# A change to a kernel

A Trainium2 kernel in raw Bass. Each change is traced through the code before it is run; then its result is given, and at the end why.

## The inputs

The reference program's inputs, by name, type and shape:

~~~text
x: float32 [8, 30, 30, 512]
L0_conv_w_q: float32 [512, 512]
L0_conv_b_q: float32 [512]
L0_conv_w_k: float32 [512, 512]
L0_conv_b_k: float32 [512]
L0_conv_w_v: float32 [512, 512]
L0_conv_b_v: float32 [512]
L0_conv_w_o: float32 [512, 512]
L0_conv_b_o: float32 [512]
L0_conv_dist_bias: float32 [60, 8]
L0_conv_dir_bias: float32 [16, 8]
L0_conv_ln1_g: float32 [512]
L0_conv_ln1_b: float32 [512]
L0_conv_w1: float32 [512, 2048]
L0_conv_b1: float32 [2048]
L0_conv_w2: float32 [2048, 512]
L0_conv_b2: float32 [512]
L0_conv_ln2_g: float32 [512]
L0_conv_ln2_b: float32 [512]
~~~

## The kernel

This version passes the check below. Parts that the changes do not touch are left out, as marked.

~~~python
from contextlib import ExitStack
import concourse.bass as bass
from concourse import mybir
F32 = mybir.dt.float32
F32R = mybir.dt.float32r
I32 = mybir.dt.int32
ALU = mybir.AluOpType
ACT = mybir.ActivationFunctionType
P = 128
IMAGES, GRID, D = 8, 30, 512
S = GRID * GRID
NH = 8
DK = D // NH
FF = 2048
KC = D // P
PAIRS = NH // 2
# ... lines 17 to 19 left out
ROWS = 4
TILE = ROWS * GRID
TILES = -(-GRID // ROWS)
LAST = S - (TILES - 1) * TILE
SPAD = TILES * TILE
HALF = S // 2
SHIFTS = GRID + ROWS * (TILES - 1) + 2
UROWS, UCOLS = SHIFTS + ROWS - 1, 2 * GRID - 1
WINDOW = SHIFTS * GRID
# ... lines 29 to 35 stand in the diff
        def sem(name):
            return ctx.enter_context(nc.semaphore(name))
        CH = 413
        NCH = UROWS * UCOLS // CH
        assert NCH * CH == UROWS * UCOLS
# ... lines 41 to 58 stand in the diff
            def _(sp):
# ... lines 60 to 89 stand in the diff
                    dve.wait_ge(u_ready, j + 1)
                    nc.vector.tensor_copy(u_sb[:, j * CH:(j + 1) * CH], u_ps[0:NH, j % 4, 0:CH]).then_inc(u_copied, 1)
                n = 0
                for i in range(2):
# ... lines 94 to 104 stand in the diff
                for j in range(NCH):
                    if j >= 4:
# ... lines 107 to 113 stand in the diff
        def ps(name):
# ... lines 115 to 155 stand in the diff
        turned = sem("turned")
# ... lines 157 to 181 stand in the diff
                for counted in from_one:
                    sp.sem_inc(counted, 1)
# ... lines 184 to 295 stand in the diff
                            if t == 0 and c is not None:
                                stage(b, 0, c)
                            if t == 0 and h:
# ... lines 299 to 321 stand in the diff
                    top = (SHIFTS - ROWS + 1 - ROWS * t) * GRID + GRID - 1
                    nc.vector.tensor_tensor_reduce(s1[0:TILE, :, 0:HALF], s1[0:TILE, :, 0:HALF], window(h, TILE, top),
                                                   1.0, -3e38, ALU.add, ALU.max, maxima[:, t:t + 1]).then_inc(maxed, 1)
                def spread_max(b, h):
                    dve.wait_ge(turned, b * NH + (h + 1))
                    a = s1[0:TILES, 0:1, 0:TILE].to_broadcast([TILES, TILES, TILE])
# ... lines 328 to 343 stand in the diff
                            first_max(b, 0, i)
# ... lines 345 to 353 stand in the diff
                                first_max(b, h + 1, before)
                            add_bias(b, h, t)
# ... lines 356 to 387 stand in the diff
                    mm.then_inc(v_ready, 1)
                    for i in between[1:]:
                        first_scores(b, 0, i)
                def first_scores(b, h, t):
# ... lines 392 to 398 stand in the diff
                        pe.wait_ge(maxed, b * STEPS + (TILES * h + t))
                    for n in range(2):
                        mm = nc.tensor.matmul(s1[0:TILE, n, 0:HALF], q_hi2[0:DK, s, t * TILE:(t + 1) * TILE],
                                              k_hilo[0:DK, s, n * HALF:(n + 1) * HALF], start=True, stop=True)
                    mm.then_inc(first_ready, 1)
                def turn_max(b, h):
                    pe.wait_ge(maxed, b * STEPS + TILES * (h + 1))
                    nc.tensor.matmul(s1[0:TILES, 0, 0:TILE], maxima[:, :], ident[:, :], start=True, stop=True)\
                      .then_inc(turned, 1)
                def scores(b, h, t):
                    s, m, i = h % 2, tile_rows(t), TILES * h + t
                    if t == 0:
                        pe.wait_ge(lo_split, b * NH + (h + 2))
                        pe.wait_ge(max_spread, b * NH + (h + 2))
# ... lines 413 to 419 stand in the diff
                                         start=True, stop=False)
                    for n in range(2):
                        q = slice(n * HALF, (n + 1) * HALF)
                        mm = nc.tensor.matmul(st[i % 2][0:m, n, 0:HALF], k_hi1[:, s, t * TILE:t * TILE + m], q_lom[:, s, q],
                                              start=False, stop=True)
# ... lines 425 to 444 stand in the diff
                        if t == TURN_V:
                            turn_max(b, 0)
# ... lines 447 to 453 stand in the diff
                                turn_max(b, h + 1)
                            if before is not N:
                                first_scores(b, h + 1, before)
# ... lines 457 to 462 left out
                            for u in range(2 if t == TILES - 1 else 1 if t and len(late) > PV_LAG else 0):
                                weigh_values(b, *late.pop(0), h + 1, between if not u else N)
                            if t == 1 and c is not None:
# ... lines 466 to 471 stand in the diff
TT = SUB * SUBS
NT = TOKENS // TT
NEWTON = 3
RSQRT_MAGIC = 0x5F3759DF
def feed_forward(nc, dram):
    with ExitStack() as ctx:
        def sb(name, shape, dt=F32):
            return ctx.enter_context(nc.sbuf_tensor(name, shape, dt))
        def ps(name, shape):
            return ctx.enter_context(nc.psum_tensor(name, shape, F32))
        def sem(name):
            return ctx.enter_context(nc.semaphore(name))
# ... lines 484 to 490 left out
        ident = sb("ident2", [SUB, SUB])
# ... lines 492 to 506 left out
        sums = sb("sums_sb", [P, NH * TOKENS // P])
# ... lines 508 to 523 left out
        x_landed = [sem("x_landed_even"), sem("x_landed_odd")]
# ... lines 525 to 559 left out
        with nc.Block() as block:
            @block.sync
            def _(sp):
                def load_context(t, c):
# ... lines 564 to 566 left out
                    sp.sem_inc(sp_passed, 1)
# ... lines 568 to 573 left out
                def load_x(t, u, e):
                    sp.wait_ge(out_stored[e], u * 16)
                    sp.dma_start(res[:, e], dram["x"][bass.ds(t * TT, TT), :].rearrange("(s p) n -> p s n", p=SUB))\
                      .then_inc(x_landed[e], 16)
                def load_weights(n):
                    name, to, begin, end = weights[n]
                    with sp.Fori(begin, end) as k:
                        sp.dma_start(to[1][:, bass.ds(k, 1)].rearrange("p a n -> p (a n)").bitcast(F32),
                                     dram[name][bass.ds(k * P, P), :]).then_inc(weights_landed[n], 16)
                def front(t, u, e):
                    sp.dma_start(sums[:, :], dram["sums"].rearrange("h (a n) -> (h a) n", a=P // NH)).then_inc(sums_landed, 16)
                    load_weights(0)
                    for row, name in ((bo_row, "b_o"), (g1_row, "ln1_g"), (be1_row, "ln1_b"), (g2_row, "ln2_g"),
                                      (be2_row, "ln2_b"), (b2_row, "b2")):
                        sp.dma_start(row[:, :], dram[name].to_broadcast([SUB, D])).then_inc(rows_landed, 16)
                    for col, name in ((b1_col, "b1"), (g1_col, "ln1_g_col"), (be1_col, "ln1_b_col")):
                        sp.dma_start(col[:, :], dram[name]).then_inc(rows_landed, 16)
# ... lines 591 to 619 left out
            def _(pool):
# ... lines 621 to 648 left out
                def first(t, u, e):
                    nc.gpsimd.memset(ident[:, :], 0.0).then_inc(ident_set, 1)
                    pool.wait_ge(ident_set, 1)
                    nc.gpsimd.affine_select(out=ident[:, :], in_=ident[:, :], compare_op=ALU.not_equal, fill=1.0,
                                            base=0, pattern=[[-1, SUB]], channel_multiplier=1).then_inc(ident_set, 1)
# ... lines 654 to 713 left out
            def _(dve):
# ... lines 715 to 748 left out
                def h_lower(t, f):
                    dve.wait_ge(h_hi, t * FC + (f + 1))
                    nc.vector.tensor_tensor(h_t[1][:, f % 2], g[:, f % 2], h_t[0][:, f % 2].bitcast(F32),
                                            ALU.subtract).then_inc(h_split, 1)
# ... lines 753 to 757 left out
                def weights_lower(n):
                    dve.wait_ge(weights_hi, n + 1)
                    _, to, begin, end = weights[n]
                    nc.vector.tensor_tensor(to[1][:, begin:end], to[1][:, begin:end].bitcast(F32),
                                            to[0][:, begin:end].bitcast(F32), ALU.subtract).then_inc(weights_lo, 1)
                def front(t, u, e):
                    dve.wait_ge(sums_landed, 16)
                    nc.vector.reciprocal(sums[:, :], sums[:, :]).then_inc(inverted, 1)
# ... lines 766 to 807 left out
            def _(pe):
                PASSES = ((0, 0), (0, 1), (1, 0))
                def project_out(t, e, s):
# ... lines 811 to 813 left out
                    for k in range(KC):
                        for x, w in PASSES:
                            mm = nc.tensor.matmul(z_ps[0:SUB, s, :], parts_t[e][x][:, k, s * SUB:(s + 1) * SUB], wo[w][:, k, :],
                                                  start=(k + x + w == 0), stop=(k == KC - 1 and x == 1))
                    mm.then_inc(z_ready, 1)
                def turn(t, e, c):
# ... lines 820 to 823 left out
                    for s in range(SUBS):
                        mm = nc.tensor.transpose(z_ps[:, c % SUBS, s * SUB:(s + 1) * SUB], res[:, e, s, c * P:(c + 1) * P],
                                                 ident[:, :])
                    mm.then_inc(turned, 1)
                def widen(t, e, f):
# ... lines 829 to 831 left out
                    for k in range(KC):
                        for x, w in ((0, 0), (1, 0), (0, 1)):
                            mm = nc.tensor.matmul(h_ps[:, f % 2, 0:TT], w1[w][:, k, f * P:(f + 1) * P], parts_t[e][x][:, k, :],
                                                  start=(k + x + w == 0), stop=(k == KC - 1 and w == 1))
                    mm.then_inc(h_ready, 1)
                def narrow(t, f, first_tile):
# ... lines 838 to 842 left out
                    for s in range(SUBS):
                        for x, w in PASSES:
                            mm = nc.tensor.matmul(y_ps[0:SUB, s, :], h_t[x][:, f % 2, s * SUB:(s + 1) * SUB], w2[w][:, f, :],
                                                  start=(f + x + w == 0), stop=(f == FC - 1 and x == 1))
                    mm.then_inc(y_step, 1)
# ... lines 848 to 854 left out
                def body(t, u, e, has_prev, has_next):
                    for f in range(FC):
# ... lines 857 to 863 left out
                        if OUT_AT <= f < OUT_AT + SUBS and has_next:
                            project_out(t + 1, 1 - e, f - OUT_AT)
                    narrow(t, FC - 1, not has_prev)
# ... lines 867 to 877 stand in the diff
    r, c = np.indices((UROWS, UCOLS))
    dh = (GRID + 1 - r).astype(np.float64)
    dw = (GRID - 1 - c).astype(np.float64)
# ... lines 881 to 887 left out
def kernel(**inputs):
# ... lines 889 to 904 left out
        arrays[name + "_col"] = columns(name)
    nc = bacc.Bacc("TRN2", target_bir_lowering=False, num_devices=1)
# ... lines 907 to 912 stand in the diff
    build(nc, dram)
    got = run_bass_kernel_spmd(nc, [arrays], core_ids=[0])
    return got.results[0]["out"].reshape(IMAGES, GRID, GRID, D)
~~~

## The check

Each version is built for the chip and then run in the instruction-level simulator with its race detector on. The run must end, and the outputs must be finite and agree with the reference within bounds. A version can fail by a data race, a semaphore race, a deadlock, NaN or inf, wrong values, a read of memory that it has not written, or a refusal by the build. The simulator fills memory that was never written with NaN and refuses most reads of bytes that still belong to an earlier tile.

## Change 1, to the kernel above

~~~diff
--- before.py
+++ after.py
@@ -29,7 +29,7 @@
 SCALE = DK ** -0.5
 def tile_rows(t):
     return TILE if t < TILES - 1 else LAST
-def prepare_tables(nc, dram, bias, wv_hi, wv_lo):
+def prepare(nc, dram, x_hi, x_lo, v_hi, k_hi1, q_hi2, ident, spread):
     with ExitStack() as ctx:
         def sb(name, shape, dt=F32):
             return ctx.enter_context(nc.sbuf_tensor(name, shape, dt))
@@ -41,18 +41,20 @@
         table = sb("table", [DISTS + DIRS, NH])
         onehot = sb("onehot", [DISTS + DIRS, UROWS * UCOLS])
         u_sb = sb("u_sb", [NH, UROWS * UCOLS])
-        raw = sb("raw", [P, 3, KC, D])
         qk_split = sb("qk_split", [P, PAIRS, 2, 2, KC, P], F32R)
+        wv_split = sb("wv_split", [P, 2, KC, D], F32R)
         u_ps = ctx.enter_context(nc.psum_tensor("u_ps", [P, 4, 512], F32))
         table_landed = sem("table_landed")
-        raw_landed = sem("raw_landed")
+        raw_landed = [sem("wq_landed"), sem("wk_landed"), sem("wv_landed")]
+        first_x_landed = sem("first_x_landed")
         u_ready = sem("u_ready")
         u_copied = sem("u_copied")
         skew_stored = sem("skew_stored")
-        bias_landed = sem("bias_landed")
+        x_hi_done = sem("first_x_hi")
         w_hi_done = sem("w_hi_done")
         w_lo_done = sem("w_lo_done")
-        qk_stored = sem("qk_stored")
+        split_stored = sem("split_stored")
+        constant_step = sem("constant_step")
         u_view = u_sb[:, :].rearrange("h (r c) -> h r c", c=UCOLS)
         with nc.Block() as block:
             @block.sync
@@ -60,30 +62,38 @@
                 sp.dma_start(table[0:DISTS, :], dram["dist_bias"]).then_inc(table_landed, 16)
                 sp.dma_start(table[DISTS:DISTS + DIRS, :], dram["dir_bias"]).then_inc(table_landed, 16)
                 sp.dma_start(onehot[:, :], dram["displacement_onehot"]).then_inc(table_landed, 16)
-                for i, name in enumerate(("w_q", "w_k", "w_v")):
-                    sp.dma_start(raw[:, i], dram[name].rearrange("(k p) n -> p k n", p=P)).then_inc(raw_landed, 16)
+                for i, name in enumerate(("w_q", "w_k")):
+                    for k in range(KC):
+                        sp.dma_start(qk_split[:, :, i, 1, k].bitcast(F32),
+                                     dram[name][k * P:(k + 1) * P, :].rearrange("p (c n) -> p c n", c=PAIRS))\
+                          .then_inc(raw_landed[i], 16)
+                sp.dma_start(wv_split[:, 1].bitcast(F32), dram["w_v"].rearrange("(k p) n -> p k n", p=P)).then_inc(raw_landed[2], 16)
+                with sp.Fori(0, KC) as k:
+                    sp.dma_start(x_lo[:, bass.ds(k, 1)].rearrange("p a n -> p (a n)").bitcast(F32),
+                                 dram["x_t"][bass.ds(k * P, P), 0:S]).then_inc(first_x_landed, 16)
                 sp.wait_ge(u_copied, NCH)
                 for w in range(GRID):
                     sp.dma_start(dram["skew"][:, w].rearrange("h (r c) -> h r c", c=GRID),
                                  u_view[:, :, GRID - 1 - w:2 * GRID - 1 - w]).then_inc(skew_stored, 16)
                 sp.wait_ge(skew_stored, 16 * GRID)
-                for a in range(ROWS):
-                    o = (ROWS - 1 - a) * GRID
-                    sp.dma_start(bias[a * GRID:(a + 1) * GRID, :, :],
-                                 dram["skew"][:, :, o:o + WINDOW].rearrange("h w n -> w h n")).then_inc(bias_landed, 16)
-                sp.wait_ge(bias_landed, 16 * ROWS)
             @block.scalar
             def _(act):
-                act.wait_ge(raw_landed, 48)
                 for i in range(2):
+                    act.wait_ge(raw_landed[i], 16 * KC)
                     for c in range(PAIRS):
-                        nc.scalar.activation(qk_split[:, c, i, 0], raw[:, i, :, c * P:(c + 1) * P],
+                        nc.scalar.activation(qk_split[:, c, i, 0], qk_split[:, c, i, 1].bitcast(F32),
                                              ACT.Copy).then_inc(w_hi_done, 1)
-                nc.scalar.activation(wv_hi[:, :, :], raw[:, 2], ACT.Copy).then_inc(w_hi_done, 1)
-                act.wait_ge(w_lo_done, 2 * PAIRS)
+                act.wait_ge(raw_landed[2], 16)
+                nc.scalar.activation(wv_split[:, 0], wv_split[:, 1].bitcast(F32), ACT.Copy).then_inc(w_hi_done, 1)
+                act.wait_ge(first_x_landed, 16 * KC)
+                for k in range(KC):
+                    nc.scalar.activation(x_hi[:, k], x_lo[:, k].bitcast(F32), ACT.Copy).then_inc(x_hi_done, 1)
+                act.wait_ge(w_lo_done, 2 * PAIRS + 1)
                 act.dma_start(dram["qk_weights"].rearrange("c p n -> p c n"),
-                              qk_split[:, :, :, :, :, :].rearrange("p c i s k n -> p c (i s k n)").bitcast(F32)).then_inc(qk_stored, 16)
-                act.wait_ge(qk_stored, 16)
+                              qk_split[:, :, :, :, :, :].rearrange("p c i s k n -> p c (i s k n)").bitcast(F32)).then_inc(split_stored, 16)
+                act.dma_start(dram["v_weights"], wv_split[:, :, :, :].rearrange("p s k n -> p (s k n)").bitcast(F32))\
+                   .then_inc(split_stored, 16)
+                act.wait_ge(split_stored, 32)
             @block.vector
             def _(dve):
                 for j in range(NCH):
@@ -94,11 +104,32 @@
                     for c in range(PAIRS):
                         n += 1
                         dve.wait_ge(w_hi_done, n)
-                        nc.vector.tensor_tensor(qk_split[:, c, i, 1], raw[:, i, :, c * P:(c + 1) * P],
+                        nc.vector.tensor_tensor(qk_split[:, c, i, 1], qk_split[:, c, i, 1].bitcast(F32),
                                                 qk_split[:, c, i, 0].bitcast(F32), ALU.subtract).then_inc(w_lo_done, 1)
                 dve.wait_ge(w_hi_done, n + 1)
-                nc.vector.tensor_tensor(wv_lo[:, :, :], raw[:, 2], wv_hi[:, :, :].bitcast(F32),
+                nc.vector.tensor_tensor(wv_split[:, 1], wv_split[:, 1].bitcast(F32), wv_split[:, 0].bitcast(F32),
                                         ALU.subtract).then_inc(w_lo_done, 1)
+                for k in range(KC):
+                    dve.wait_ge(x_hi_done, k + 1)
+                    nc.vector.tensor_tensor(x_lo[:, k], x_lo[:, k].bitcast(F32), x_hi[:, k].bitcast(F32), ALU.subtract)
+            @block.gpsimd
+            def _(pool):
+                nc.gpsimd.memset(ident[:, :], 0.0).then_inc(constant_step, 1)
+                nc.gpsimd.memset(spread[:, :, :], -1.0).then_inc(constant_step, 1)
+                pool.wait_ge(constant_step, 2)
+                nc.gpsimd.affine_select(out=ident[:, :], in_=ident[:, :], compare_op=ALU.not_equal, fill=1.0,
+                                        base=0, pattern=[[-1, TILE]], channel_multiplier=1).then_inc(constant_step, 1)
+                flat = spread[:, :, :].rearrange("p a n -> p (a n)")
+                nc.gpsimd.affine_select(out=flat, in_=flat, compare_op=ALU.is_ge, fill=0.0, base=0,
+                                        pattern=[[1, SPAD]], channel_multiplier=-TILE).then_inc(constant_step, 1)
+                pool.wait_ge(constant_step, 4)
+                nc.gpsimd.affine_select(out=flat, in_=flat, compare_op=ALU.is_ge, fill=0.0, base=TILE - 1,
+                                        pattern=[[-1, SPAD]], channel_multiplier=TILE)
+                for t in range(TILES):
+                    nc.gpsimd.memset(v_hi[:, t, :, DK:DK + 1].bitcast(F32), 1.0)
+                nc.gpsimd.memset(q_hi2[:, :, S:SPAD].bitcast(F32), 0.0).then_inc(constant_step, 1)
+                pool.wait_ge(constant_step, 5)
+                nc.gpsimd.memset(k_hi1[DK:DK + TILES, :, :].bitcast(F32), 1.0)
             @block.tensor
             def _(pe):
                 pe.wait_ge(table_landed, 48)
@@ -107,7 +138,7 @@
                         pe.wait_ge(u_copied, j - 3)
                     nc.tensor.matmul(u_ps[0:NH, j % 4, 0:CH], table[:, :], onehot[:, j * CH:(j + 1) * CH],
                                      start=True, stop=True).then_inc(u_ready, 1)
-def attention(nc, dram, bias, wv_hi, wv_lo, images):
+def attention(nc, dram, images, x_hi, x_lo, v_hi, k_hi1, q_hi2, ident, spread):
     with ExitStack() as ctx:
         def sb(name, shape, dt=F32):
             return ctx.enter_context(nc.sbuf_tensor(name, shape, dt))
@@ -115,41 +146,40 @@
             return ctx.enter_context(nc.psum_tensor(name, [P, 2, 512], F32))
         def sem(name):
             return ctx.enter_context(nc.semaphore(name))
-        x_raw = sb("x_raw", [P, 2, S])
-        x_hi = sb("x_hi", [P, KC, S], F32R)
-        x_lo = sb("x_lo", [P, KC, S], F32R)
+        bias = sb("bias", [TILE, NH, WINDOW])
         w_qk = sb("w_qk", [P, 2, 2, KC, P], F32R)
-        v = sb("v", [TILE, TILES, PAIRS, 3, DK])
+        v_lo = sb("v_lo", [TILE, TILES, D], F32R)
         probs = sb("probs", [TILE, 3, S])
-        q_f = sb("q_f", [P, 2, S])
-        k_f = sb("k_f", [P, 2, S])
-        q_hi2 = sb("q_hi2", [P, 2, SPAD], F32R)
+        p_parts = sb("p_parts", [P, 6, S], F32R)
+        wv = p_parts[:, :, :].rearrange("p a n -> p (a n)")[:, 0:2 * KC * D]
+        q_f = sb("q_f", [P, S])
+        k_f = sb("k_f", [P, S])
         k_hilo = sb("k_hilo", [P, 2, S], F32R)
-        k_hi1 = sb("k_hi1", [DK + TILES, 2, S], F32R)
         q_lom = sb("q_lom", [DK + TILES, 2, SPAD], F32R)
-        ctx_sb = sb("ctx_sb", [P, 2, S])
+        ctx_sb = sb("ctx_sb", [DK + 1, S])
         maxima = sb("maxima", [TILE, TILES])
         b_qk = sb("b_qk", [P, 2, PAIRS])
         bv = sb("bv", [TILE, D])
-        ident = sb("ident", [TILE, TILE])
-        spread = sb("spread", [TILES, TILES, TILE])
         st = [ps("st0"), ps("st1")]
         s1 = ps("s1")
         ct = ps("ct")
-        x_landed = [sem("x_landed0"), sem("x_landed1")]
+        x_landed = sem("x_landed")
+        x_upper_done = sem("x_upper_done")
         x_split = sem("x_split")
         wqk_landed = sem("wqk_landed")
+        wv_landed = sem("wv_landed")
         small_landed = sem("small_landed")
-        constants_set = sem("constants_set")
+        bias_landed = sem("bias_landed")
         qk_ready = sem("qk_ready")
         qk_staged = sem("qk_staged")
         head_hi = sem("head_hi")
         hi_copied = sem("hi_copied")
+        q_lo_done = sem("q_lo_done")
         lo_split = sem("lo_split")
-        pool_step = sem("pool_step")
-        pool_passed = sem("pool_passed")
         v_ready = sem("v_ready")
         v_staged = sem("v_staged")
+        v_upper_done = sem("v_upper_done")
+        v_split = sem("v_split")
         first_ready = sem("first_ready")
         first_seen = sem("first_seen")
         maxed = sem("maxed")
@@ -157,25 +187,46 @@
         max_spread = sem("max_spread")
         scores_ready = sem("scores_ready")
         biased = sem("biased")
+        p_upper_done = sem("p_upper_done")
         exped = sem("exped")
+        split_by_pool = sem("split_by_pool")
+        split_by_dve = sem("split_by_dve")
         pv_done = sem("pv_done")
         ctx_copied = sem("ctx_copied")
-        ctx_stored = [sem("ctx_stored0"), sem("ctx_stored1")]
+        ctx_stored = sem("ctx_stored")
         STEPS = NH * TILES
         N = None
-        FIRST = {True: [(N, N, N), (N, N, N), (N, 0, N), (1, N, N), (2, N, 3), (4, N, 5), (6, N, 7), (N, N, N)],
+        FIRST = {True: [(N, N, N), (N, N, N), (N, N, N), (N, 0, 1), (2, N, 3), (4, N, 5), (6, N, 7), (N, N, N)],
                  False: [(N, N, N), (N, 0, N), (1, N, N), (2, N, 3), (4, N, N), (5, N, 6), (7, N, N), (N, N, N)]}
         FIRST_V = [[], [], [0, 1], [2, 3], [4, 5], [6, 7], [], []]
         TURN_V = 6
         PV_LAG = 2
+        DVE_TILES = (1, 4)
+        QK_LOWER_AT = 3
         def halves(a):
             return a.rearrange("p (t n) -> p t n", t=2)
         def window(h, rows, top):
             stop = top - S
             return halves(bias[0:rows, h, top:(stop if stop >= 0 else None):-1])
-        def stages_pair(h):
-            return h // 2 + 1 if h % 2 == 0 and h // 2 + 1 < PAIRS else None
-        from_one = [x_split, qk_ready, v_ready, lo_split, max_spread, scores_ready, biased, pv_done, ctx_copied, *ctx_stored]
+        def pair_after(h):
+            return (h + 1) // 2 if h % 2 and h + 1 < NH else None
+        def wait_split(eng, b, s):
+            t = s % TILES
+            mine = [u for u in range(TILES) if (u in DVE_TILES) == (t in DVE_TILES)]
+            count = s // TILES * len(mine) + mine.index(t) + 1
+            eng.wait_ge(split_by_dve if t in DVE_TILES else split_by_pool, b * (NH * len(mine)) + (count + 1))
+        def lower_probs(eng, ops, b, h, t):
+            s, m = TILES * h + t, tile_rows(t)
+            eng.wait_ge(exped, b * STEPS + (s + 1))
+            eng.wait_ge(pv_done, b * STEPS + (s - 1 if s >= 3 else 1))
+            ops.tensor_tensor(p_parts[0:m, 3 + s % 3], probs[0:m, s % 3], p_parts[0:m, s % 3].bitcast(F32), ALU.subtract)\
+               .then_inc(split_by_dve if t in DVE_TILES else split_by_pool, 1)
+        def each_image(eng, image):
+            with eng.Fori(0, images - 1) as b:
+                image(b, True)
+            image(images - 1, False)
+        from_one = [x_split, qk_ready, v_ready, lo_split, max_spread, scores_ready, biased, pv_done, ctx_copied,
+                    ctx_stored, split_by_dve, split_by_pool]
         with nc.Block() as block:
             @block.sync
             def _(sp):
@@ -184,112 +235,123 @@
         with nc.Block() as block:
             @block.sync
             def _(sp):
+                def load_pair(c):
+                    sp.dma_start(w_qk[:, :, :, :, :].rearrange("p i s k n -> p (i s k n)").bitcast(F32),
+                                 dram["qk_weights"][c]).then_inc(wqk_landed, 16)
+                def load_v_weights():
+                    sp.dma_start(wv.bitcast(F32), dram["v_weights"]).then_inc(wv_landed, 16)
                 sp.dma_start(b_qk[:, 0], dram["b_q"]).then_inc(small_landed, 16)
                 sp.dma_start(b_qk[:, 1], dram["b_k"]).then_inc(small_landed, 16)
                 sp.dma_start(bv[:, :], dram["b_v"].to_broadcast([TILE, D])).then_inc(small_landed, 16)
-                with sp.Fori(0, images) as b:
-                    for k in range(KC):
-                        if k >= 2:
-                            sp.wait_ge(x_split, b * KC + (k - 1 + 1))
-                        else:
-                            sp.wait_ge(x_split, b * KC + 1)
-                        sp.dma_start(x_raw[:, k % 2, :], dram["x_t"][k * P:(k + 1) * P, bass.ds(b * S, S)])\
-                          .then_inc(x_landed[k % 2], 16)
-                    for c in range(PAIRS):
+                with sp.Fori(0, 1):
+                    load_pair(0)
+                    load_v_weights()
+                for a in range(ROWS):
+                    o = (ROWS - 1 - a) * GRID
+                    sp.dma_start(bias[a * GRID:(a + 1) * GRID, :, :],
+                                 dram["skew"][:, :, o:o + WINDOW].rearrange("h w n -> w h n")).then_inc(bias_landed, 16)
+                def image(b, has_next):
+                    for c in range(1, PAIRS):
                         sp.wait_ge(qk_ready, b * (2 * PAIRS) + (2 * c + 1))
-                        sp.dma_start(w_qk[:, :, :, :, :].rearrange("p i s k n -> p (i s k n)").bitcast(F32),
-                                     dram["qk_weights"][c]).then_inc(wqk_landed, 16)
+                        load_pair(c)
+                    if has_next:
+                        sp.wait_ge(v_ready, b * TILES + (TILES + 1))
+                        sp.wait_ge(qk_ready, b * (2 * PAIRS) + (2 * PAIRS + 1))
+                        load_pair(0)
+                        with sp.Fori(0, KC) as k:
+                            sp.dma_start(x_lo[:, bass.ds(k, 1)].rearrange("p a n -> p (a n)").bitcast(F32),
+                                         dram["x_t"][bass.ds(k * P, P), bass.ds(b * S + S, S)]).then_inc(x_landed, 16)
+                        sp.wait_ge(pv_done, b * STEPS + (STEPS + 1))
+                        load_v_weights()
+                each_image(sp, image)
             @block.gpsimd
             def _(pool):
-                nc.gpsimd.memset(ident[:, :], 0.0).then_inc(pool_step, 1)
-                nc.gpsimd.memset(spread[:, :, :], -1.0).then_inc(pool_step, 1)
-                pool.wait_ge(pool_step, 2)
-                nc.gpsimd.affine_select(out=ident[:, :], in_=ident[:, :], compare_op=ALU.not_equal, fill=1.0,
-                                        base=0, pattern=[[-1, TILE]], channel_multiplier=1).then_inc(pool_step, 1)
-                flat = spread[:, :, :].rearrange("p a n -> p (a n)")
-                nc.gpsimd.affine_select(out=flat, in_=flat, compare_op=ALU.is_ge, fill=0.0, base=0,
-                                        pattern=[[1, SPAD]], channel_multiplier=-TILE).then_inc(pool_step, 1)
-                pool.wait_ge(pool_step, 4)
-                nc.gpsimd.affine_select(out=flat, in_=flat, compare_op=ALU.is_ge, fill=0.0, base=TILE - 1,
-                                        pattern=[[-1, SPAD]], channel_multiplier=TILE).then_inc(pool_step, 1)
-                for t in range(TILES):
-                    nc.gpsimd.memset(v[:, t, :, 1, :], 1.0).then_inc(pool_step, 1)
-                pool.wait_ge(pool_step, 5 + TILES)
-                nc.gpsimd.memset(q_hi2[:, :, S:SPAD].bitcast(F32), 0.0).then_inc(pool_step, 1)
-                pool.wait_ge(pool_step, 6 + TILES)
-                nc.gpsimd.memset(k_hi1[DK:DK + TILES, :, :].bitcast(F32), 1.0).then_inc(pool_step, 1)
-                pool.wait_ge(pool_step, 7 + TILES)
-                nc.gpsimd.engine_nop().then_inc(constants_set, 1)
-                base = 7 + TILES
-                per = KC + NH
-                with pool.Fori(0, images) as b:
-                    pool.wait_ge(qk_ready, b * (2 * PAIRS) + 1)
-                    pool.wait_ge(v_ready, b * TILES + 1)
-                    for k in range(KC):
-                        pool.wait_ge(x_landed[k % 2], (b * (KC // 2) + (k // 2 + 1)) * 16)
-                        pool.sem_inc(pool_passed, 1)
-                        nc.gpsimd.tensor_copy(x_hi[:, k], x_raw[:, k % 2]).then_inc(pool_step, 1)
-                        pool.wait_ge(pool_step, b * per + (base + k + 1))
-                        nc.gpsimd.tensor_tensor(x_lo[:, k], x_raw[:, k % 2], x_hi[:, k].bitcast(F32),
-                                                ALU.subtract).then_inc(x_split, 1)
-                        pool.wait_ge(x_split, b * KC + (k + 2))
+                def lower_qk(b, h):
+                    s, r = h % 2, DK * (h % 2)
+                    pool.wait_ge(hi_copied, b * NH + (h + 1))
+                    nc.gpsimd.tensor_tensor(q_lom[0:DK, s, 0:S], q_f[r:r + DK], q_hi2[r:r + DK, s, 0:S].bitcast(F32),
+                                            ALU.subtract).then_inc(q_lo_done, 1)
+                    pool.wait_ge(q_lo_done, b * NH + (h + 1))
+                    nc.gpsimd.tensor_tensor(k_hilo[DK:P, s], k_f[r:r + DK], k_hilo[r:r + DK, s].bitcast(F32),
+                                            ALU.subtract).then_inc(lo_split, 1)
+                    pool.wait_ge(lo_split, b * NH + (h + 2))
+                def lower_x(b, k):
+                    pool.wait_ge(x_upper_done, b * KC + (k + 1))
+                    nc.gpsimd.tensor_tensor(x_lo[:, k], x_lo[:, k].bitcast(F32), x_hi[:, k].bitcast(F32),
+                                            ALU.subtract).then_inc(x_split, 1)
+                    pool.wait_ge(x_split, b * KC + (k + 2))
+                def image(b, has_next):
+                    lower_qk(b, 0)
                     for h in range(NH):
-                        s, j, r = h % 2, (h // 2) % 2, DK * (h % 2)
-                        pool.wait_ge(hi_copied, b * NH + (h + 1))
-                        nc.gpsimd.tensor_tensor(q_lom[0:DK, s, 0:S], q_f[r:r + DK, j], q_hi2[r:r + DK, s, 0:S].bitcast(F32),
-                                                ALU.subtract).then_inc(pool_step, 1)
-                        pool.wait_ge(pool_step, b * per + (base + KC + h + 1))
-                        nc.gpsimd.tensor_tensor(k_hilo[DK:P, s], k_f[r:r + DK, j], k_hilo[r:r + DK, s].bitcast(F32),
-                                                ALU.subtract).then_inc(lo_split, 1)
-                        pool.wait_ge(lo_split, b * NH + (h + 2))
+                        for t in range(TILES):
+                            if t not in DVE_TILES:
+                                lower_probs(pool, nc.gpsimd, b, h, t)
+                                wait_split(pool, b, TILES * h + t)
+                            if t == QK_LOWER_AT and h + 1 < NH:
+                                lower_qk(b, h + 1)
+                            if has_next and h == NH - 1 and t < KC:
+                                lower_x(b, t)
+                each_image(pool, image)
             @block.scalar
             def _(act):
                 def stage(b, i, c):
                     act.wait_ge(qk_ready, b * (2 * PAIRS) + (2 * c + i + 2))
-                    act.wait_ge(lo_split, b * NH + (1 + (2 * (c - 1) if c >= 2 else 0)))
-                    out = halves(q_f[:, c % 2, S - 1::-1]) if i == 0 else halves(k_f[:, c % 2, :])
-                    nc.scalar.activation(out, s1[:, :, 0:HALF], ACT.Identity, bias=b_qk[:, i, c:c + 1],
+                    act.wait_ge(lo_split, b * NH + (2 * c + 1))
+                    src = st[0] if c == 0 and i == 1 else s1
+                    out = halves(q_f[:, S - 1::-1]) if i == 0 else halves(k_f[:, :])
+                    nc.scalar.activation(out, src[:, :, 0:HALF], ACT.Identity, bias=b_qk[:, i, c:c + 1],
                                          scale=SCALE if i == 0 else 1.0).then_inc(qk_staged, 1)
                 def upper(b, h, part):
-                    s, j, r = h % 2, (h // 2) % 2, DK * (h % 2)
+                    s, r = h % 2, DK * (h % 2)
                     if part == 0:
                         act.wait_ge(qk_staged, b * (2 * PAIRS) + (2 * (h // 2) + 2))
                         act.wait_ge(scores_ready, b * STEPS + (1 + (TILES * (h - 1) if h else 0)))
-                        nc.scalar.activation(q_hi2[0:DK, s, 0:S], q_f[r:r + DK, j], ACT.Copy)
-                        nc.scalar.activation(k_hilo[0:DK, s], k_f[r:r + DK, j], ACT.Copy).then_inc(head_hi, 1)
+                        nc.scalar.activation(q_hi2[0:DK, s, 0:S], q_f[r:r + DK], ACT.Copy)
+                        nc.scalar.activation(k_hilo[0:DK, s], k_f[r:r + DK], ACT.Copy).then_inc(head_hi, 1)
                     else:
-                        nc.scalar.activation(q_hi2[DK:P, s, 0:S], q_f[r:r + DK, j], ACT.Copy)
+                        nc.scalar.activation(q_hi2[DK:P, s, 0:S], q_f[r:r + DK], ACT.Copy)
                         if r:
-                            nc.scalar.activation(k_hilo[DK:P, s], k_f[r:r + DK, j], ACT.Copy)
-                        nc.scalar.activation(k_hi1[0:DK, s], k_f[r:r + DK, j], ACT.Copy).then_inc(hi_copied, 1)
+                            nc.scalar.activation(k_hilo[DK:P, s], k_f[r:r + DK], ACT.Copy)
+                        nc.scalar.activation(k_hi1[0:DK, s], k_f[r:r + DK], ACT.Copy).then_inc(hi_copied, 1)
+                def upper_v(b, t):
+                    act.wait_ge(v_staged, b * TILES + (t + 1))
+                    m = tile_rows(t)
+                    nc.scalar.activation(v_hi[0:m, t, :, 0:DK], probs[0:m, t % 3, 0:D].rearrange("p (h n) -> p h n", n=DK),
+                                         ACT.Copy).then_inc(v_upper_done, 1)
+                def upper_x(b, k):
+                    act.wait_ge(x_landed, b * (KC * 16) + KC * 16)
+                    nc.scalar.activation(x_hi[:, k], x_lo[:, k].bitcast(F32), ACT.Copy).then_inc(x_upper_done, 1)
                 def exponentials(b, h, t):
-                    act.wait_ge(biased, b * STEPS + (TILES * h + t + 2))
-                    a = probs[0:tile_rows(t), (TILES * h + t) % 3, :]
+                    s, m = TILES * h + t, tile_rows(t)
+                    act.wait_ge(biased, b * STEPS + (s + 2))
+                    if s < 3:
+                        act.wait_ge(v_ready, b * TILES + (TILES + 1))
+                    else:
+                        act.wait_ge(pv_done, b * STEPS + (s - 1))
+                    a = probs[0:m, s % 3]
+                    nc.scalar.activation(p_parts[0:m, s % 3], a, ACT.Exp).then_inc(p_upper_done, 1)
                     nc.scalar.activation(a, a, ACT.Exp).then_inc(exped, 1)
                 def take_context(b, h):
                     act.wait_ge(pv_done, b * STEPS + (TILES * (h + 1) + 1))
-                    act.wait_ge(ctx_stored[h % 2], b * (PAIRS * 32) + (h // 2 * 32 + 1))
-                    nc.scalar.activation(halves(ctx_sb[:, h % 2, S - 1::-1]), ct[:, :, 0:HALF],
-                                         ACT.Copy).then_inc(ctx_copied, 1)
+                    act.wait_ge(ctx_stored, b * (NH * 32) + (h * 32 + 1))
+                    nc.scalar.activation(halves(ctx_sb[:, S - 1::-1]), ct[0:DK + 1, :, 0:HALF], ACT.Copy).then_inc(ctx_copied, 1)
                 def store_context(b, h):
-                    r = DK * (h % 2)
                     act.wait_ge(ctx_copied, b * NH + (h + 2))
-                    act.dma_start(dram["ctx"][h * DK:(h + 1) * DK, bass.ds(b * S, S)], ctx_sb[r:r + DK, h % 2, :])\
-                       .then_inc(ctx_stored[h % 2], 16)
-                    act.dma_start(dram["sums"][h:h + 1, bass.ds(b * S, S)], ctx_sb[DK - r:DK - r + 1, h % 2, :])\
-                       .then_inc(ctx_stored[h % 2], 16)
-                act.wait_ge(constants_set, 1)
+                    act.dma_start(dram["ctx"][h * DK:(h + 1) * DK, bass.ds(b * S, S)], ctx_sb[0:DK, :]).then_inc(ctx_stored, 16)
+                    act.dma_start(dram["sums"][h:h + 1, bass.ds(b * S, S)], ctx_sb[DK:DK + 1, :]).then_inc(ctx_stored, 16)
                 act.wait_ge(small_landed, 48)
                 nc.scalar.mul(b_qk[:, 0], b_qk[:, 0], SCALE).then_inc(small_landed, 1)
                 act.wait_ge(small_landed, 49)
-                with act.Fori(0, images) as b:
+                def image(b, has_next):
                     stage(b, 0, 0)
                     stage(b, 1, 0)
                     upper(b, 0, 0)
                     upper(b, 0, 1)
+                    for t in range(TILES):
+                        upper_v(b, t)
                     for h in range(NH):
-                        c = stages_pair(h)
-                        if h + 1 < NH:
+                        c = pair_after(h)
+                        if h + 1 < NH and c is None:
                             upper(b, h + 1, 0)
                         for t in range(TILES):
                             exponentials(b, h, t)
@@ -299,23 +361,30 @@
                                 take_context(b, h - 1)
                             if t == 1 and c is not None:
                                 stage(b, 1, c)
+                                upper(b, h + 1, 0)
                             if t == 1 and h:
                                 store_context(b, h - 1)
                             if t == 2 and h + 1 < NH:
                                 upper(b, h + 1, 1)
+                            if has_next and h == NH - 2 and 3 <= t < 3 + KC:
+                                upper_x(b, t - 3)
                     take_context(b, NH - 1)
                     store_context(b, NH - 1)
-                for stored in ctx_stored:
-                    act.wait_ge(stored, images * PAIRS * 32 + 1)
+                each_image(act, image)
+                act.wait_ge(ctx_stored, images * NH * 32 + 1)
             @block.vector
             def _(dve):
                 def take_v(b, t):
                     dve.wait_ge(v_ready, b * TILES + (t + 2))
                     m = tile_rows(t)
-                    src = st[t // 2 % 2][0:m, t % 2, :].rearrange("p (c e n) -> p c e n", e=2, n=DK)
-                    nc.vector.tensor_tensor(v[0:m, t, :, 0:3:2, :], src,
-                                            bv[0:m, :].rearrange("p (c e n) -> p c e n", e=2, n=DK),
+                    nc.vector.tensor_tensor(probs[0:m, t % 3, 0:D], st[(t // 2 + 1) % 2][0:m, t % 2, :], bv[0:m, :],
                                             ALU.add).then_inc(v_staged, 1)
+                def lower_v(b, t):
+                    dve.wait_ge(v_upper_done, b * TILES + (t + 1))
+                    m = tile_rows(t)
+                    nc.vector.tensor_tensor(v_lo[0:m, t].rearrange("p (h n) -> p h n", n=DK),
+                                            probs[0:m, t % 3, 0:D].rearrange("p (h n) -> p h n", n=DK),
+                                            v_hi[0:m, t, :, 0:DK].bitcast(F32), ALU.subtract).then_inc(v_split, 1)
                 def first_max(b, h, t):
                     dve.wait_ge(first_ready, b * STEPS + (TILES * h + t + 1))
                     dve.sem_inc(first_seen, 1)
@@ -328,16 +397,16 @@
                     nc.vector.tensor_tensor(q_lom[DK:DK + TILES, h % 2, :].rearrange("p (a n) -> p a n", a=TILES),
                                             a, spread[:, :, :], ALU.mult).then_inc(max_spread, 1)
                 def add_bias(b, h, t):
-                    s = TILES * h + t
+                    s, m = TILES * h + t, tile_rows(t)
                     dve.wait_ge(scores_ready, b * STEPS + (s + 2))
-                    dve.wait_ge(pv_done, b * STEPS + (1 + (s - 2 if s >= 3 else 0)))
-                    m = tile_rows(t)
+                    if s >= 3:
+                        wait_split(dve, b, s - 3)
                     top = ROWS * (TILES - 1 - t) * GRID + S - 1
                     nc.vector.tensor_tensor(halves(probs[0:m, s % 3, :]), st[s % 2][0:m, :, 0:HALF], window(h, m, top),
                                             ALU.add).then_inc(biased, 1)
-                dve.wait_ge(constants_set, 1)
                 dve.wait_ge(small_landed, 48)
-                with dve.Fori(0, images) as b:
+                dve.wait_ge(bias_landed, 16 * ROWS)
+                def image(b, has_next):
                     dve.wait_ge(pv_done, b * STEPS + 1)
                     for t in range(TILES):
                         for i in FIRST_V[t]:
@@ -345,9 +414,12 @@
                         if t == TURN_V:
                             spread_max(b, 0)
                         take_v(b, t)
+                        if t:
+                            lower_v(b, t - 1)
+                    lower_v(b, TILES - 1)
                     for h in range(NH):
                         for t in range(TILES):
-                            before, after, between = FIRST[stages_pair(h) is not None][t] if h + 1 < NH else (N, N, N)
+                            before, after, between = FIRST[pair_after(h) is not None][t] if h + 1 < NH else (N, N, N)
                             if t == TILES - 1 and h + 1 < NH:
                                 spread_max(b, h + 1)
                             if before is not N:
@@ -356,32 +428,44 @@
                             for i in (after, between):
                                 if i is not N:
                                     first_max(b, h + 1, i)
+                            if t - 1 in DVE_TILES:
+                                lower_probs(dve, nc.vector, b, h, t - 1)
+                each_image(dve, image)
             @block.tensor
             def _(pe):
                 def project(b, i, c):
+                    out = s1
                     if i == 0:
                         pe.wait_ge(wqk_landed, (b * PAIRS + (c + 1)) * 16)
-                        pe.wait_ge(max_spread, b * NH + (1 + (2 * c - 1 if c else 0)))
+                        pe.wait_ge(max_spread, b * NH + (2 * c + 1))
+                    elif c == 0:
+                        out = st[0]
+                        pe.wait_ge(biased, b * STEPS + 1)
                     else:
                         pe.wait_ge(qk_staged, b * (2 * PAIRS) + (2 * c + 1))
                     for k in range(KC):
                         for w, xs in ((0, x_hi), (0, x_lo), (1, x_hi)):
                             for n in range(2):
-                                mm = nc.tensor.matmul(s1[:, n, 0:HALF], w_qk[:, i, w, k, :],
+                                mm = nc.tensor.matmul(out[:, n, 0:HALF], w_qk[:, i, w, k, :],
                                                       xs[:, k, n * HALF:(n + 1) * HALF],
                                                       start=(k == 0 and w == 0 and xs is x_hi),
                                                       stop=(k == KC - 1 and w == 1))
                     mm.then_inc(qk_ready, 1)
                 def project_v(b, t, between):
                     m = tile_rows(t)
+                    if t == 0:
+                        pe.wait_ge(wv_landed, b * 16 + 16)
+                    if t == 2:
+                        pe.wait_ge(qk_staged, b * (2 * PAIRS) + 2)
                     if t < 4:
                         pe.wait_ge(biased, b * STEPS + 1)
                     else:
                         pe.wait_ge(v_staged, b * TILES + (t - 3))
                     for k in range(KC):
-                        for xs, w in ((x_hi, wv_hi), (x_hi, wv_lo), (x_lo, wv_hi)):
-                            mm = nc.tensor.matmul(st[t // 2 % 2][0:m, t % 2, :], xs[:, k, t * TILE:t * TILE + m], w[:, k, :],
-                                                  start=(k == 0 and xs is x_hi and w is wv_hi),
+                        for xs, w in ((x_hi, 0), (x_hi, 1), (x_lo, 0)):
+                            at = (w * KC + k) * D
+                            mm = nc.tensor.matmul(st[(t // 2 + 1) % 2][0:m, t % 2, :], xs[:, k, t * TILE:t * TILE + m], wv[:, at:at + D],
+                                                  start=(k == 0 and xs is x_hi and w == 0),
                                                   stop=(k == KC - 1 and xs is x_lo))
                         if k == KC // 2 - 1 and between:
                             first_scores(b, 0, between[0])
@@ -392,7 +476,7 @@
                     s = h % 2
                     if t == 0:
                         pe.wait_ge(head_hi, b * NH + (h + 1))
-                        pe.wait_ge(qk_staged, b * (2 * PAIRS) + 2 * min(PAIRS, (h + 1) // 2 + 1 if h else 1))
+                        pe.wait_ge(qk_staged, b * (2 * PAIRS) + 2 * (h // 2 + 1))
                         if h:
                             pe.wait_ge(max_spread, b * NH + (h + 1))
                     else:
@@ -413,7 +497,7 @@
                     if i < 2:
                         pe.wait_ge(v_staged, b * TILES + TILES)
                     else:
-                        pe.wait_ge(biased, b * STEPS + (i - 1 + 1))
+                        pe.wait_ge(biased, b * STEPS + i)
                     for n in range(2):
                         q = slice(n * HALF, (n + 1) * HALF)
                         nc.tensor.matmul(st[i % 2][0:m, n, 0:HALF], k_hilo[:, s, t * TILE:t * TILE + m], q_hi2[:, s, q],
@@ -425,20 +509,26 @@
                     mm.then_inc(scores_ready, 1)
                 def weigh_values(b, h, t, h_next=None, between=None):
                     m, i = tile_rows(t), TILES * h + t
-                    pe.wait_ge(exped, b * STEPS + (i + 1))
+                    pe.wait_ge(p_upper_done, b * STEPS + (i + 1))
                     if t == 0:
                         pe.wait_ge(ctx_copied, b * NH + (h + 1))
-                    e = h % 2
-                    vs = v[0:m, t, h // 2, e:e + 2, :].rearrange("p a n -> p (a n)")
+                        if h == 0:
+                            pe.wait_ge(v_split, b * TILES + TILES)
                     for n in range(2):
-                        mm = nc.tensor.matmul(ct[:, n, 0:HALF], vs, probs[0:m, i % 3, n * HALF:(n + 1) * HALF],
-                                              start=(t == 0), stop=(t == TILES - 1))
-                        if n == 0 and between is not N:
-                            first_scores(b, h_next, between)
+                        nc.tensor.matmul(ct[0:DK + 1, n, 0:HALF], v_hi[0:m, t, h], p_parts[0:m, i % 3, n * HALF:(n + 1) * HALF],
+                                         start=(t == 0), stop=False)
+                    for n in range(2):
+                        nc.tensor.matmul(ct[0:DK, n, 0:HALF], v_lo[0:m, t, h * DK:(h + 1) * DK],
+                                         p_parts[0:m, i % 3, n * HALF:(n + 1) * HALF], start=False, stop=False)
+                    if between is not N:
+                        first_scores(b, h_next, between)
+                    wait_split(pe, b, i)
+                    for n in range(2):
+                        mm = nc.tensor.matmul(ct[0:DK + 1, n, 0:HALF], v_hi[0:m, t, h], p_parts[0:m, 3 + i % 3, n * HALF:(n + 1) * HALF],
+                                              start=False, stop=(t == TILES - 1))
                     mm.then_inc(pv_done, 1)
-                pe.wait_ge(constants_set, 1)
-                with pe.Fori(0, images) as b:
-                    pe.wait_ge(x_split, b * KC + (KC + 1))
+                def image(b, has_next):
+                    pe.wait_ge(x_split, b * KC + 1)
                     project(b, 0, 0)
                     project(b, 1, 0)
                     for t in range(TILES):
@@ -447,7 +537,7 @@
                         project_v(b, t, FIRST_V[t])
                     late = []
                     for h in range(NH):
-                        c = stages_pair(h)
+                        c = pair_after(h)
                         for t in range(TILES):
                             before, after, between = FIRST[c is not None][t] if h + 1 < NH else (N, N, N)
                             if t == TILES - 1 and h + 1 < NH:
@@ -466,6 +556,7 @@
                                 project(b, 1, c)
                     for at in late:
                         weigh_values(b, *at)
+                each_image(pe, image)
 TOKENS = IMAGES * S
 SUB = 120
 SUBS = 3
@@ -867,11 +958,19 @@
                 tiles(pe, front, body, nothing)
 def build(nc, dram, images=IMAGES):
     with ExitStack() as ctx:
-        bias = ctx.enter_context(nc.sbuf_tensor("bias", [TILE, NH, WINDOW], F32))
-        wv_hi = ctx.enter_context(nc.sbuf_tensor("wv_hi", [P, KC, D], F32R))
-        wv_lo = ctx.enter_context(nc.sbuf_tensor("wv_lo", [P, KC, D], F32R))
-        prepare_tables(nc, dram, bias, wv_hi, wv_lo)
-        attention(nc, dram, bias, wv_hi, wv_lo, images)
+        def sb(name, shape, dt=F32):
+            return ctx.enter_context(nc.sbuf_tensor(name, shape, dt))
+        kept = {
+            "x_hi": sb("x_hi", [P, KC, S], F32R),
+            "x_lo": sb("x_lo", [P, KC, S], F32R),
+            "v_hi": sb("v_hi", [TILE, TILES, NH, DK + 1], F32R),
+            "k_hi1": sb("k_hi1", [DK + TILES, 2, S], F32R),
+            "q_hi2": sb("q_hi2", [P, 2, SPAD], F32R),
+            "ident": sb("ident", [TILE, TILE]),
+            "spread": sb("spread", [TILES, TILES, TILE]),
+        }
+        prepare(nc, dram, **kept)
+        attention(nc, dram, images, **kept)
     feed_forward(nc, dram)
 def displacement_onehot():
     import numpy as np
@@ -907,6 +1006,7 @@
     dram = {name: nc.dram_tensor(name, a.shape, mybir.dt.from_np(a.dtype), kind="ExternalInput").ap()
             for name, a in arrays.items()}
     for name, shape in (("skew", (NH, GRID, UROWS * GRID)), ("qk_weights", (PAIRS, P, 4 * KC * P)),
+                        ("v_weights", (P, 2 * KC * D)),
                         ("ctx", (D, TOKENS)), ("sums", (NH, TOKENS)), ("inverse", (NH, TOKENS))):
         dram[name] = nc.dram_tensor(name, shape, F32, kind="Internal").ap()
     dram["out"] = nc.dram_tensor("out", (TOKENS, D), F32, kind="ExternalOutput").ap()
~~~

### Trace

1. Inventory, in diff order.
- `prepare`: new signature. `raw`, `wv_hi`, `wv_lo` go. `wv_split`, a list `raw_landed`, `first_x_landed`, `x_hi_done`, `split_stored` and `constant_step` come.
- Prepare SP: weights land in the lower halves, the first image's x lands in `x_lo`, and the bias loads leave.
- Prepare ACT/DVE: in-place splits, a `v_weights` store, x split. A Pool block builds the constants.
- Attention buffers: `bias`, `v_lo`, `p_parts` (with `wv` over it), single `q_f`/`k_f`, `ctx_sb` of 65 partitions.
- Schedule helpers: `pair_after`, `wait_split`, `lower_probs`, `each_image`, two split semaphores, `FIRST[True]`.
- SP loads the next image. Pool lowers q, k, p, x. ACT gains `upper_v`, `upper_x` and a second Exp. DVE gains `lower_v` and `lower_probs`.
- PE: `st[0]` for the first k projection, rotated `st` for V, three-pass PV into `ct`.
- `build` and the dram list: kept tensors, `v_weights`.

2. Space. S=900, TILE=120, TILES=8, SPAD=960, WINDOW=1800. Kept bytes: 14400+14400+16640+7200+7680+480+3840 = 64640. Attention: 57600+8192+16384+10800+21600+3600+3600+7200+7680+3600+32+32+2048 = 142368. Total 207008. The Trainium skill puts usable SBUF near 208 KiB, so about 5,800 bytes remain. PSUM: `st0`, `st1`, `s1`, `ct` take two banks each, exactly eight.

3. Prepare splits. ACT waits `raw_landed[i]` at 64 (four DMAs), then copies pair by pair. DVE waits `w_hi_done` 1..8 in the same i,c order, then 9 for wv. `w_lo_done` reaches 9 and ACT waits `2 * PAIRS + 1` = 9 before both stores, then 32. x: four DMAs, wait 64, DVE waits `x_hi_done` k+1. Each in-place subtract follows ACT's read of the same bytes.

4. Could Pool's constants be stale? `constant_step` reaches 2 after both memsets, 4 after two selects, and the third select waits for 4. The last select and the memsets go to disjoint bytes and are consumed after the block ends. DVE's final x subtracts also have no increment. The old `wv_lo` subtract was the ninth `w_lo_done`, which no printed wait asked for, so the block's end is what ordered it for attention; the new ones rest on that too. How the block ends is not printed.

5. `wv` over `p_parts`: 4096 of 5400 elements, slots 0 to 4. PE waits `wv_landed` b*16+16. ACT's Exp into slots 0..2 at s<3 waits `v_ready` b*8+9, all V tiles projected. Slots 3..5 are written after `exped`, behind that wait. The reload waits `pv_done` b*64+65; PE had waited every split, so Pool and DVE reads are finished too. Closed.

6. Projection banks. `project(b,1,0)` writes `st[0]` after `biased` b*64+1. V tiles 0,1 use `st[1]`, 2,3 `st[0]`, 4,5 `st[1]`, 6,7 `st[0]`. At t=2 PE waits `qk_staged` b*8+2, so ACT has read `st[0]`. At t=4 it waits `v_staged` b*8+1: tile 0, same bank. Scores 0 and 1 wait for all eight staged tiles.

7. V staging in `probs[t % 3]`. Tile 3 overwrites slot 0; `lower_v(b, 0)` ran at t=1 after `v_upper_done` 1, so ACT and DVE have both read it. DVE's opening `pv_done` wait covers the previous image's `probs`, `v_hi` and `v_lo`. PE waits `v_split` 8 before the first PV. The ones column 64 comes from prepare and ACT writes only 0:DK.

8. Split counts. DVE tiles are 1,4; Pool has 0,2,3,5,6,7. For s=0 the count is 1 and the wait is 2, counters starting at 1. For s=12 (t=4): 1*2+1+1=4, wait 5: tiles 1,4,9,12. For s=63: 7*6+5+1=48, wait 49. Next image adds 48 or 16. All agree.

9. Probability rotation. Exp s waits `pv_done` s-1, meaning s-2 products, through tile s-3. `lower_probs` has the same bound for slot 3+s%3. `add_bias` waits the split of s-3, whose producer read `probs` after both Exps. The first Exp only reads `a` and the second replaces it; ScalarE is strict FIFO by the Trainium skill, and each element's read precedes its replacement.

10. Is there a cycle through DVE? PE weighs tile s-2 at step s; the two-pop step at t=7 takes 5 and 6. `weigh(1)` at step 3 needs DVE's split from iteration 2. `weigh(4)` at step 6 needs iteration 5, which first waits `first_max` of the `between` entry. That first score is issued inside `weigh(3)` at step 5, before `wait_split(pe, b, i)`, and needs `p_upper_done` of tile 3 and the `maxed` count of the `before` entry, whose `first_max` iteration 5 runs first. In odd heads iteration 3 needs first scores 0 and 1; 1 is inside `weigh(1)`, whose split is already in iteration 2. Tile 6 at step 7 needs Pool, which waits PV of tile 3. No cycle. Lines 457 to 462 are left out, so the append is inferred from `late.pop(0)`.

11. Head boundary. ACT at t=0 runs Exp, `stage(b,0,c)`, then `take_context`, which needs the previous tile 7, weighed in PE step 1. Scores 1 there needs biases only through previous tile 7. `project(b,1,c)` follows in step 1 and needs `stage(b,0,c)`, already ahead of `take_context`. Closed.

12. Single `q_f`/`k_f`. For c=1 at h=1, stage waits `lo_split` b*8+3: heads 0 and 1 lowered. Pool lowers head 1 at h=0,t=3, after ACT's `upper(1,1)` at t=2. For c=0 in the next image the wait is for all eight. `upper(b, h+1, 0)` at odd h moved after stage 1, and FIRST[True] starts first scores at t=3. `first_scores` waits `head_hi` and `qk_staged` 2*(h//2+1): 4 for head 2, good.

13. Next x. SP waits `v_ready` b*8+9 and `qk_ready` b*8+9; the last projection is at h=5. ACT waits `x_landed` b*64+64 at h=6,t=3..6 and then overwrites `x_hi`. Pool lowers at h=7,t=0..3. `x_split` becomes 5 and PE waits 5 for b=1. The last image loads no next x and waits nothing extra.

14. PV and context. `ct[0:65]` starts at t=0 per bank, then `v_lo` into 0:64, then p_lo into 0:65, start False; bits were set by the first write. `v_hi[0:m, t, h]` gives 65 stationary columns in F32R, moving 450; the Trainium skill does not say an odd column count is illegal. Row 64 sums p_hi and p_lo, matching the `sums` store. `ctx_sb` reuse waits `ctx_stored` h*32+1, all earlier DMAs complete; final 2049.

15. Bias: `skew_stored` is awaited before the first block ends, DVE waits `bias_landed` 64 before any window read. `load_pair(0)` and `v_weights` read data whose stores were awaited at 32.

16. Weighing: no fault was reached. The riskiest new access is the V weights reloaded over `p_parts`, closed by `sp.wait_ge(pv_done, b * STEPS + (STEPS + 1))` and the `v_ready` wait in `exponentials`. Remaining doubt lies in the 65-column F32R operand and the unprinted block end. A pass is forecast.

Verdict before the run: it passes the check (chance of passing: 80 in 100).

### Result

The version failed with a data race.

~~~text
RaceCondition: Single-core race (core 0)
WRITE(probs) without proper synchronization with prior op READ(probs) which is DVE instruction #49, but this WRITE is only synchronized with DVE instructions through #48.
Prior Instruction I-2227 : DVE TensorTensor wait:S[v_upper_done]>=R[DVE_tmp_2190] out=[dt.float32r@v_lo_set+2048:[[4096, 120], [1, 512]]] in=[dt.float32@probs_set+900:[[2700, 120], [1, 512]], dt.float32@v_hi_set+2080:[[4160, 120], [65, 8], [1, 64]]] op=AluOpType.subtract  update:S[v_split]++1
Current Instruction I-2239 : DVE TensorTensor wait:S[v_ready]>=R[DVE_tmp_2236] out=[dt.float32@probs_set+900:[[2700, 60], [1, 512]]] in=[dt.float32@st0_set+512:[[1024, 60], [1, 512]], dt.float32@bv_set:[[512, 60], [1, 512]]] op=AluOpType.add  update:S[v_staged]++1
~~~

## Trying a fix

The write is `take_v(b, 7)`: 60 rows, `probs` slot 7 % 3 = 1. The read, DVE #49, is `lower_v(b, 4)`, issued after `take_v(b, 5)`. The latest proof of DVE progress is `lower_v(b, 5)` waiting for `v_upper_done` 6; ACT's sixth copy waited for `take_v(b, 5)`, #48. Step 7 took DVE issue order for completion. The added `lower_v` read causes this. `add_bias` 0 and 1 likewise overwrite slots read by `lower_v` 6 and 7, with proof only through `take_v(b, 7)`. In `exponentials`, the second Exp writes `a` without waiting for the first Exp's read on ACT. A repair must wait for those DVE reads' completion. A wait inside `lower_v` covers every later DVE write; if the two Exps need a wait too, ACT needs its own on `p_upper_done`.

~~~diff
--- before.py
+++ after.py
@@ -331,4 +331,5 @@
                     a = probs[0:m, s % 3]
                     nc.scalar.activation(p_parts[0:m, s % 3], a, ACT.Exp).then_inc(p_upper_done, 1)
+                    act.wait_ge(p_upper_done, b * STEPS + (s + 1))
                     nc.scalar.activation(a, a, ACT.Exp).then_inc(exped, 1)
                 def take_context(b, h):
@@ -386,4 +387,5 @@
                                             probs[0:m, t % 3, 0:D].rearrange("p (h n) -> p h n", n=DK),
                                             v_hi[0:m, t, :, 0:DK].bitcast(F32), ALU.subtract).then_inc(v_split, 1)
+                    dve.wait_ge(v_split, b * TILES + (t + 1))
                 def first_max(b, h, t):
                     dve.wait_ge(first_ready, b * STEPS + (TILES * h + t + 1))
~~~

`v_split` starts at 0 and gains eight per image, so b*8+t+1 counts the subtract just issued. `p_upper_done` starts at 0 and gains 64 per image, matching b*64+s+1. Each wait follows its own increment on the same engine, so neither adds a deadlock or leaves an earlier increment uncounted. No space changes. The remaining risk is a hidden fault in head rotation, numeric bounds or the 65-column products; the printed waits show none. Chance of passing: 83 in 100.

The patched version passed the check.

The run confirms that the waits suffice for this check; the patched version was not run on a chip. The patch cures the reported fault with more order than needed: DVE waits for its own subtract after every `lower_v`. By the printed order, a wait before each `take_v` from tile 3 and one before the first `add_bias`, each for all the `v_split` increments issued so far, would also cover these `probs` reads. "ACT needs its own" is not proven.

## Why change 1 failed

The deciding rule comes from the message: issue order on DVE does not count, so the write must be tied by a wait or an explicit drain to the completed read. Before the change `take_v` wrote `v` directly, with no copy in `probs` and no `lower_v`, so DVE had no such read to await. The same rule applies to the first two `add_bias` writes of an image, which the failing run did not reach.

On a chip harm is unlikely: the Trainium skill gives VectorE a strict FIFO, and several DVE instructions separate the pair. Its measured same-engine hazard is read-after-write, which one intervening op removes. No chip run was made.

The trace in hindsight. Step 7 went wrong. It tested tile 3 alone and wrote "`lower_v(b, 0)` ran at t=1 after `v_upper_done` 1, so ACT and DVE have both read it." Tiles 3 to 6 happen to be covered: a later `first_max`, or for tile 6 the turn of the maxima, leads PE's waits and then DVE's past the old read. For tile 7, `FIRST_V[6]` and `FIRST_V[7]` are empty and `first_max(b, 0, 7)` comes before `lower_v(b, 4)`, so that cover ends. Running the last trip would have shown that only PE waited `v_split`, at all eight.

Step 9 considered `add_bias` from s=3 on and missed the unawaited reads at s=0 and s=1. Its argument for the two Exps also rests on FIFO order. The patched version adds a wait between them.

To carry over. When a change adds a later read of a rotating buffer on the same engine that refills it, trace for every reuse, the last included, a semaphore path or an explicit drain between that read and the overwrite. Covering waits through other engines may stop where their schedule list is empty.
